# A change to a kernel

A Trainium2 kernel in raw Bass. Each change is traced through the code before it is run; then its result is given, and at the end why.

## The inputs

From the reference program:

~~~python
kernel_name = 'mk_macaron_d1_jaxref_r8_05fe4f'
~~~

The reference program's inputs, by name, type and shape:

~~~text
L0_attn_x: float32 [8, 512, 128]
L0_attn_Wq: float32 [128, 128]
L0_attn_Wk: float32 [128, 64]
L0_attn_Wv: float32 [128, 64]
L0_attn_Wo: float32 [128, 128]
L0_attn_head_scales: float32 [8]
L0_attn_head_dirs: float32 [8, 3]
L0_ffn_gate_w: float32 [16, 128]
L0_ffn_w1: float32 [16, 128, 512]
L0_ffn_w2: float32 [16, 512, 128]
~~~

## The kernel

This version passes the check below. Parts that the changes do not touch are left out, as marked.

~~~python
from contextlib import ExitStack
import numpy as np
import concourse.bass as bass
from concourse import mybir
F32 = mybir.dt.float32
BF16 = mybir.dt.bfloat16
I32 = mybir.dt.int32
ALU = mybir.AluOpType
ACT = mybir.ActivationFunctionType
X = mybir.AxisListType.X
P = 128
B, T, D = 8, 512, 128
TOKENS = B * T
TILES = TOKENS // P
TB = T // P
H, KV, HD = 8, 4, 16
G = H // KV
SINKS = 4
E, FF = 16, 512
# ... lines 20 to 23 left out
FC = FF // P
ROW = D + 4
MEAN, RSTD, WEIGHT, TOKEN = D, D + 1, D + 2, D + 3
NOWHERE = 8000.0
# ... lines 28 to 35 stand in the diff
SINK_FROM = 2
ST = TB - SINK_FROM
def constants():
    p = np.arange(P)
    q = np.arange(P)
    tabs, cols = {}, {}
    def add(name, a):
        a = np.ascontiguousarray(a, np.float32).reshape(P, -1)
        tabs[name] = a
        cols[name] = a.shape[1]
    add("ident", np.eye(P))
    inv_freq = (np.float32(1.0) / np.float32(10000.0) ** (np.arange(0, HD, 2, dtype=np.float32) / np.float32(HD))).astype(np.float32)
    pos = (np.arange(TB)[None, :] * P + p[:, None]).astype(np.float32)
    ang = (pos[:, :, None] * inv_freq[None, None, :]).astype(np.float32)
    cos, sin = np.cos(ang), np.sin(ang)
    add("cos", np.concatenate([cos, cos], -1))
    add("sin", np.concatenate([-sin, sin], -1))
    add("descend", np.broadcast_to(E - np.arange(E), (P, E)))
# ... lines 54 to 64 stand in the diff
        cols16[name] = tabs16[name].shape[1]
    addh("identb", np.eye(P))
    prev = np.where(p[None, :] > q[:, None], 0.0, MASKED)
    own = np.where(p[None, :] <= q[:, None], 0.0, MASKED)
    addh("window", np.concatenate([prev, own], 1))
    addh("turned_window", np.concatenate([prev.T, own.T], 1))
# ... lines 71 to 85 left out
class Count:
    def __init__(self, sem):
        self.sem, self.base, self.local, self.turn = sem, 0, 0, None
    def enter(self, turn, per):
        self.base, self.local, self.turn, self.per = self.value(), 0, turn, per
    def leave(self, turns):
        assert self.local == self.per, (self.sem, self.local, self.per)
        self.base, self.local, self.turn = self.base + turns * self.per, 0, None
# ... lines 94 to 99 left out
class Bank:
    def __init__(self):
        self.last = None
    def take(self, eng, i, sem, reads, wait=lambda eng, s, value: eng.wait_ge(s, value)):
        if self.last is not None:
            s, value, at = self.last
            v = value(at if isinstance(at, int) == isinstance(i, int) else i - 1)
            if not isinstance(v, int) or v > 0:
                wait(eng, s, v)
        self.last = (sem, reads, i)
# ... lines 110 to 112 left out
def macaron(nc, x, Wq, Wk, Wv, Wo, head_scales, head_dirs, gate_w, w1, w2, out):
# ... lines 114 to 127 left out
    with ctx:
        def sb(name, shape, dt=F32):
            return ctx.enter_context(nc.sbuf_tensor(name, shape, dt))
        def sem(name):
            return ctx.enter_context(nc.semaphore(name))
        cft = sb("cft", [P, cf.shape[1]])
        cht = sb("cht", [P, ch.shape[1]], BF16)
        tab = {k: cft[:, a:b] for k, (a, b) in at.items()}
        tab16 = {k: cht[:, a:b] for k, (a, b) in ath.items()}
        ident, identb = tab["ident"], tab16["identb"]
# ... lines 138 to 161 left out
        lexp = sb("lexp", [P, TB, E])
        lsum = sb("lsum", [P, TB])
        cand = sb("cand", [P, TB, E])
        first = sb("first", [P, TB])
        onehot = sb("onehot", [P, TB, E], BF16)
        place = sb("place", [P, TB, E])
        base = sb("base", [P, E])
        slot = sb("slot", [P, TB])
# ... lines 170 to 173 left out
        pay = [sb(f"pay{i}", [P, TB, ROW]) for i in range(PAYS)]
# ... lines 175 to 182 left out
        astats = sb("astats", [P, TB, 6])
        amv = sb("amv", [P, TB, 2])
        aveps = sb("aveps", [P, TB])
        arstd = sb("arstd", [P, TB])
        anbias = sb("anbias", [P, TB])
        an = sb("an", [P, TB, D])
# ... lines 189 to 193 left out
        qk = [sb(f"qk{i}", [P, TB, HEADS, RG]) for i in range(3)]
        rtmp = sb("rtmp", [P, TB, H + KV, HD])
        dprod = sb("dprod", [P, TB, H, 3])
        dsum = sb("dsum", [P, TB, H])
        dscaled = sb("dscaled", [P, TB, H])
        qkT = sb("qkT", [P, TB, 3 * P])
        qnT = [sb(f"qnT{i}", [P, G, P]) for i in range(2)]
        ksink = sb("ksink", [P, KV * SINKS])
# ... lines 202 to 211 stand in the diff
        on = sb("on", [P, D])
        oT = sb("oT", [P, P])
        sc = [ctx.enter_context(nc.psum_tensor(f"sc{i}", [P, 2, 512], F32)) for i in range(2)]
# ... lines 215 to 220 stand in the diff
        fresh_out = [sem("fresh_out0"), sem("fresh_out1")]
        x_in = [sem("x_in0"), sem("x_in1")]
        x_copied = sem("x_copied")
        x1_in = sem("x1_in")
# ... lines 225 to 228 left out
        vec_chain = sem("vec_chain")
# ... lines 230 to 241 left out
        r_exp = sem("r_exp")
        r_onehot = sem("r_onehot")
        r_rank = sem("r_rank")
        r_based = sem("r_based")
        r_slots = sem("r_slots")
        r_payx = sem("r_payx")
        scattered = [sem(f"scattered{i}") for i in range(PAYS)]
# ... lines 249 to 258 left out
        a_var = sem("a_var")
        a_rstd = sem("a_rstd")
        a_shift = sem("a_shift")
        a_xn = sem("a_xn")
# ... lines 263 to 269 left out
        a_vs = sem("a_vs")
        a_vsink = sem("a_vsink")
# ... lines 272 to 274 left out
        s_ready = sem("s_ready")
        s_maxed = sem("s_maxed")
        sink_ready = sem("sink_ready")
        nm_ready = sem("nm_ready")
# ... lines 279 to 288 stand in the diff
        u_copied = sem("u_copied")
        u_turned = sem("u_turned")
        o_normed = sem("o_normed")
        o_turned = sem("o_turned")
        o_copied = sem("o_copied")
# ... lines 294 to 296 left out
        def wait(eng, s, value):
            if not isinstance(value, int) or value > 0:
                eng.wait_ge(s, value)
# ... lines 300 to 305 left out
        def has(i, n):
            return not isinstance(i, int) or 0 <= i < n
# ... lines 308 to 332 left out
        HALVES = (range(0, TB // 2), range(TB // 2, TB))
        LAST = 2 * B - 1
# ... lines 335 to 345 left out
        def sink_tile(b, t):
            return b * ST + t - SINK_FROM
        block = ctx.enter_context(nc.Block())
        @block.sync
        def _(sp):
# ... lines 351 to 410 left out
            for b in range(B):
                wait(sp, x1_in, 16 * b)
                sp.dma_start(xall[:, TB * b:TB * (b + 1), :], x1_b[b]).then_inc(x1_in, 16)
# ... lines 414 to 422 left out
        def _(pe):
            mm, turn = nc.tensor.matmul, nc.tensor.transpose
            bank4, bank5, bank6, bank7 = Bank(), Bank(), Bank(), Bank()
            def warm(n, into=sc[1][:, 1, :]):
                for _ in range(n):
                    mm(into, identb, cht[:, 0:512], start=True, stop=True)
            pe.wait_ge(tables_in, 48)
            bank6.take(pe, 0, gw_copied, lambda i: 1)
            turn(b6[:, 0:E], gw[:, :], ident[0:E, 0:E]).then_inc(gw_turned, 1)
            def r_turn(g, i, g_of, bank, ps, normed, ts=range(TB)):
                bank.take(pe, i, r_xnT, lambda i: g_of(i) + 1)
                for t in ts:
                    pe.wait_ge(r_xn, normed + (t + 1))
                    last = turn(ps[:, P * t:P * (t + 1)], xn[:, t, :], ident)
                last.then_inc(r_turned, 1)
            def r_logit(g, i, g_of, bank, ps, ts=range(TB)):
                pe.wait_ge(r_xnT, g + 1)
                bank.take(pe, i, r_diff, lambda i: g_of(i) + 1)
                for t in ts:
                    last = mm(ps[:, E * t:E * (t + 1)], xnT[:, t, :], gwT[:, :], start=(t == ts[0]), stop=(t == ts[-1]), skip_group_check=True)
                last.then_inc(r_logits, 1)
# ... lines 444 to 450 stand in the diff
                              onehot[:, ts[0] + t:ts[0] + t + 1, :].to_broadcast([P, n - t, E]), start=False, stop=(t == n - 1), skip_group_check=True)
                last.then_inc(r_rank, 1)
            def route_step(k):
                if has(k + 1, B):
                    r_turn(k + 1, k, lambda i: i + 1, bank4, b4, (k + 1) * TB)
# ... lines 456 to 461 left out
            def experts(phase):
                g0 = PAIRS * phase
                def turn_in(p):
                    g = p + g0
                    wait(pe, e_rows, (max(g - 2, g0) if isinstance(p, int) else g - 2) * PC)
                    for c in range(PC):
                        pe.wait_ge(e_xn, g * PC + (c + 1))
                        last = turn(b4[:, P * c:P * (c + 1)] if c < 4 else b5[:, 0:P], en[:, c, :], ident)
                    last.then_inc(e_turned, 1)
# ... lines 471 to 479 left out
                def down(p, a):
# ... lines 481 to 483 left out
                    for f in range(FC):
                        pe.wait_ge(e_gelu, (g * 2 + a) * FC + f + 1)
                        last = mm(yps[a], w2s[a][:, f, :], hT[a][:, f, :], start=(f == 0), stop=(f == FC - 1))
                    last.then_inc(e_yps[a], 1)
                def turn_back(p):
# ... lines 489 to 495 left out
                    for c in range(PC):
                        last = turn(b4[:, P * c:P * (c + 1)] if c < 4 else b5[:, 0:P], yT[:, c, :], ident)
# ... lines 498 to 531 left out
            def a_turn(bb, b):
                bank6.take(pe, b, a_xnT, lambda b: b + 4)
                for t in range(TB):
                    pe.wait_ge(a_xn, bb * TB + (t + 1))
                    last = turn(b6[:, P * t:P * (t + 1)], an[:, t, :], ident)
                last.then_inc(a_turned, 1)
            def a_project(bb, b, half):
                pe.wait_ge(a_xnT, bb + 1)
                bank6.take(pe, b, a_qkv_copied, lambda b: (b + 2) * 2 + half + 1)
                for u in range(2):
                    last = mm(b6[:, 2 * D * u:2 * D * (u + 1)], anT[:, 2 * half + u, :], wqkv[:, :],
                              start=(u == 0), stop=(u == 1), skip_group_check=True)
                last.then_inc(a_qkv, 1)
            def turn_qk(n, t, bb, b, d):
                pe.wait_ge(a_bent, bb + 1)
                bank4.take(pe, b, qk_copied, lambda b: b * TB + d + 1)
                for i in range(3):
                    last = turn(b4[:, P * i:P * (i + 1)], qk[bb % 3][:, t, KV * i:KV * (i + 1), :].rearrange("p h c -> p (h c)"), ident)
                last.then_inc(qk_turned, 1)
            def turn_qn(n, t, b):
                pe.wait_ge(nm_ready, n + 1)
                bank6.take(pe, b, qn_copied, lambda b: b * TB + t + 1)
                for g in range(G):
                    last = turn(b6[:, P * g:P * (g + 1)], qk[b % 3][:, t, KV * g:KV * (g + 1), :].rearrange("p h c -> p (h c)"), ident)
                last.then_inc(qn_turned, 1)
            def masks(n, t, h, maxed):
# ... lines 558 to 560 left out
                for jj in range(2):
                    bank = sc[h][:, jj, :].rearrange("p (b g q) -> p b g q", b=2, g=G)
                    mm(bank[:, lo:], identb, table[:, lo:].unsqueeze(2).to_broadcast([P, 2 - lo, G, P]),
                       start=True, stop=False, skip_group_check=True)
            def score(t, j, g):
                lo = 0 if t else P
                rows_j = slice(RG * j, RG * j + HD)
                bank = sc[j // 2][:, j % 2, :].rearrange("p (g k) -> p g k", g=G)
# ... lines 569 to 571 left out
            def turned_score(t, j, kb):
                rows_j = slice(RG * j, RG * j + HD + 1)
                bank = sc[j // 2][:, j % 2, :].rearrange("p (b g q) -> p b g q", b=2, g=G)
                return mm(bank[:, kb], qkT[rows_j, t - 1 + kb, G * P:], qnT[t % 2][rows_j], start=False, stop=(kb == 1), skip_group_check=True)
            def both_scores(c, tc, k, t, h):
                fresh_half, old_half = has(c, TILES), has(k, TILES)
                if old_half:
                    pe.wait_ge(qn_copied, k + 1)
# ... lines 580 to 585 left out
                for i in range(2):
# ... lines 587 to 591 left out
                    for jj in range(2):
                        if old_half and (i or t):
                            last_t = turned_score(t, 2 * (1 - h) + jj, i)
                            if i and jj:
# ... lines 596 to 614 stand in the diff
                wait(pe, u_copied, n)
                wait(pe, o_normed, n)
                pe.wait_ge(st_exp, n * 2 + 2)
                first = 0 if t else 1
                for kb in range(first, 2):
                    for j in range(KV):
                        last = mm(b5[2 * HD * j:2 * HD * (j + 1), 0:G * P], vaug[:, t - 1 + kb, j, :],
                                  probs[t % 2][:, j, kb].rearrange("p g q -> p (g q)"),
                                  start=(kb == first), stop=(t < SINK_FROM and kb == 1), skip_group_check=True)
# ... lines 624 to 641 stand in the diff
                mm(b7[:, 0:D], oT[:, :], wo[:, :], start=True, stop=True).then_inc(wo_ready, 1)
            def step(b):
                for t in range(TB):
                    k = b * TB + t
                    c, d, e, f = k + 1, k + 2, k - 1, k - 2
                    tc, td, te = (t + 1) % TB, (t + 2) % TB, (t - 1) % TB
                    be, bd = b + (t - 1) // TB, b + (t + 2) // TB
                    both_scores(c, tc, k - 1, te, 0)
                    if has(k, TILES):
                        turn_qn(k, t, b)
                    if has(f, TILES):
# ... lines 653 to 687 stand in the diff
                r_logit(full, B, lambda i: full, bank7, b7)
                turn_sums(TILES - 2)
                values(TILES - 1, TB - 1)
                sink_product(TB - 1, B - 1)
# ... lines 692 to 712 left out
            bank4.drain(pe, 0)
            bank6.drain(pe, 0)
            bank7.drain(pe, 0)
            experts(1)
        @block.scalar
        def _(act):
            act.wait_ge(gw_turned, 1)
            nc.scalar.copy(gwT[:, :], b6[:, 0:E]).then_inc(gw_copied, 1)
            def normalise(n0, dst, r, nb, done, which=range(TB)):
                for t in which:
                    nc.scalar.activation(dst[:, t, :], tiles(n0 + t, 1).rearrange("p a d -> p (a d)"), ACT.Identity,
                                         scale=r[:, t:t + 1], bias=nb[:, t:t + 1]).then_inc(done, 1)
# ... lines 725 to 727 left out
            def r_copy(g, ps=b4, ts=range(TB)):
                act.wait_ge(r_turned, g + 1)
                wait(act, r_logits, min(g, LAST))
                nc.scalar.copy(xnT[:, ts[0]:ts[-1] + 1].rearrange("p t c -> p (t c)"), ps[:, P * ts[0]:P * (ts[-1] + 1)]).then_inc(r_xnT, 1)
            def r_exps(g, ts=range(TB)):
                act.wait_ge(r_diff, g + 1)
                some = slice(ts[0], ts[-1] + 1)
# ... lines 735 to 750 left out
            def experts(phase):
# ... lines 752 to 759 left out
                def y_copy(p, a):
# ... lines 761 to 763 left out
                    nc.scalar.copy(yT[:, :, HALF * a:HALF * (a + 1)], yps[a].rearrange("p (c q) -> p c q", c=PC)).then_inc(e_yT[a], 1)
# ... lines 765 to 775 left out
            act.wait_ge(sinks_cleared, 1)
            def a_norm_wait(bb):
                wait_apart(act, a_turned, bb)
                wait_apart(act, a_shift, bb + 1)
            def qkv_copy(bb, half):
                act.wait_ge(a_qkv, bb * 2 + half + 1)
                wait(act, a_roped, bb * 2)
                ps = b6[:, :].rearrange("p (u h d) -> p u h d", u=2, d=HD)
                nc.scalar.copy(qkv[:, 2 * half:2 * half + 2], ps[:, :, 0:H + KV])
                nc.scalar.copy(vall[:, bass.ds(bb * TB + 2 * half, 2)].rearrange("p u k d -> p u (k d)"),
                               b6[:, :].rearrange("p (u c) -> p u c", u=2)[:, :, D + KV * HD:]).then_inc(a_qkv_copied, 1)
            def sums_copy(f):
# ... lines 788 to 802 stand in the diff
            def qn_copy(k, t):
                act.wait_ge(qn_turned, k + 1)
                nc.scalar.copy(qnT[t % 2][:].rearrange("p g q -> p (g q)"), b6[:, 0:G * P]).then_inc(qn_copied, 1)
            def exps(k, t, h):
                act.wait_ge(st_ready, k * 2 + h + 1)
                wait(act, pv_ready, k - 1)
                if t:
                    nc.scalar.activation(probs[t % 2][:, 2 * h:2 * h + 2].rearrange("p j b g q -> p j (b g q)"),
                                         sc[h][:], ACT.Exp).then_inc(st_exp, 1)
# ... lines 812 to 822 stand in the diff
                nc.scalar.copy(anT[:].rearrange("p t c -> p (t c)"), b6[:, :]).then_inc(a_xnT, 1)
# ... lines 824 to 840 stand in the diff
                        r_norm_wait(b - 1 + B)
# ... lines 842 to 867 stand in the diff
                exps(TILES - 1, TB - 1, 1)
                r_exps(LAST - 1)
                r_pay(B - 2)
                r_norm_wait(LAST)
                normalise((B - 1) * TB, xn, rstd[1], nbias, r_xn, HALVES[0])
                out_copy(TILES - 2)
                r_copy(LAST, turned, HALVES[0])
# ... lines 875 to 878 left out
                r_norm_wait(LAST + 1)
# ... lines 880 to 888 left out
        def _(dve):
            v = nc.vector
            chain = Count(vec_chain)
            def link(ins, wait=wait):
                ins.then_inc(vec_chain, 1)
                wait(dve, vec_chain, chain.up())
            def mark(ins):
                ins.then_inc(vec_chain, 1)
                return chain.up()
            def need(value):
                wait(dve, vec_chain, value)
            def fresh_ranks():
                v.tensor_copy(base[:, :], tab["base"])
                link(v.tensor_copy(tok_now[:, :], tab["token"]))
            def means(n0, st, m, ve, done, ts=range(TB)):
                some = slice(ts[0], ts[-1] + 1)
                for t in ts:
                    ins = v.bn_stats(st[:, t, :], tiles(n0 + t, 1).rearrange("p a d -> p (a d)"))
                link(ins, wait_apart)
                for t in ts:
                    ins = v.bn_aggr(m[:, t, :], st[:, t, :])
                link(ins)
                v.tensor_scalar(ve[:, some], m[:, some, 1], EPS, None, ALU.add).then_inc(done, 1)
            def shift(m, r, nb, done, ts=range(TB)):
                some = slice(ts[0], ts[-1] + 1)
                v.scalar_tensor_tensor(nb[:, some], m[:, some, 0], -1.0, r[:, some], ALU.mult, ALU.mult).then_inc(done, 1)
            def r_shift_of(g, s, ts=range(TB)):
                dve.wait_ge(r_rstd, g + 1)
                wait(dve, r_xn, min(g, LAST) * TB)
                shift(mv[s], rstd[s], nbias, r_shift, ts)
            def r_route(g, s, n, before, ps, ts=range(TB)):
                n_ts, some = len(ts), slice(ts[0], ts[-1] + 1)
# ... lines 921 to 924 left out
                v.tensor_tensor(ldiff[:, some], logits, lmax[:, some].unsqueeze(2).to_broadcast([P, n_ts, E]), ALU.subtract).then_inc(r_diff, 1)
                dve.wait_ge(r_diff, g + 1)
                candidates = mark(v.scalar_tensor_tensor(cand[:, some], ldiff[:, some], 0.0, tab["descend"].unsqueeze(1).to_broadcast([P, n_ts, E]), ALU.is_equal, ALU.mult))
                need(candidates)
                chosen = mark(v.tensor_reduce(first[:, some], cand[:, some], X, ALU.max))
                need(chosen)
                v.tensor_tensor(onehot[:, some], cand[:, some], first[:, some].unsqueeze(2).to_broadcast([P, n_ts, E]), ALU.is_equal).then_inc(r_onehot, 1)
                wait(dve, scattered[s], before)
                v.tensor_copy(pay[s][:, some, MEAN], mv[n][:, some, 0])
# ... lines 934 to 959 stand in the diff
            r_means(0)
            dve.wait_ge(tables_in, 48)
            fresh_ranks()
            r_shift_of(0, 0)
# ... lines 964 to 978 left out
            def experts(phase):
                g0 = PAIRS * phase
                def norm(p):
# ... lines 982 to 984 left out
                    for c in range(PC):
                        r = rows[:, bass.ds(p, 1), c, :].rearrange("p a w -> p (a w)")
                        v.tensor_scalar(en[:, c, :], r[:, 0:D], r[:, MEAN:MEAN + 1], r[:, RSTD:RSTD + 1], ALU.subtract, ALU.mult).then_inc(e_xn, 1)
                def copy_in(p):
# ... lines 989 to 992 left out
                    v.tensor_copy(enT[:, 4, :], b5[:, 0:P]).then_inc(e_xT, 1)
                def add_back(p, u, before):
# ... lines 995 to 999 left out
                    for c in range(PC):
                        v.scalar_tensor_tensor(yrow[u][:, c, :], b4[:, P * c:P * (c + 1)] if c < 4 else b5[:, 0:P],
                                               r[:, c, WEIGHT:WEIGHT + 1], r[:, c, 0:D], ALU.mult, ALU.add).then_inc(e_rows, 1)
# ... lines 1003 to 1012 left out
            v.tensor_scalar(hs4[:], hs[:, :].rearrange("p (j g) -> p g j", g=G), 1.0 / SCALE, None, ALU.mult).then_inc(weights_scaled, 1)
            dve.wait_ge(weights_scaled, 1)
            fresh_ranks()
            def maxima(n, t, h):
                wait_apart(dve, s_ready, n * 2 + h + 1)
                if not h:
                    wait(dve, nm_ready, n)
                lo = 0 if t else P
                table = tab16["window1" if t == 1 else "window"]
                for i in range(H // 2):
                    jj, g = i // G, i % G
                    head = KV * g + 2 * h + jj
# ... lines 1025 to 1031 stand in the diff
                if t >= SINK_FROM:
                    dve.wait_ge(sink_ready, sink_tile(b, t) + 1)
                    link(v.tensor_reduce(nsink[:, :], sinks, X, ALU.max, negate=True))
# ... lines 1035 to 1048 stand in the diff
                q3 = qk[bb % 3][:, :, 0:H, 0:3]
                d4 = dirs[:].unsqueeze(1).to_broadcast([P, TB, H, 3])
                link(v.tensor_tensor(dprod[:], q3, d4, ALU.mult))
                link(v.tensor_reduce(dsum[:], dprod[:], X, ALU.add))
                link(v.tensor_tensor(dscaled[:], dsum[:], hs4[:].rearrange("p g j -> p (g j)").unsqueeze(1).to_broadcast([P, TB, H]), ALU.mult))
                link(v.tensor_tensor(dprod[:], dscaled[:].unsqueeze(3).to_broadcast([P, TB, H, 3]), d4, ALU.mult))
                v.tensor_tensor(q3, q3, dprod[:], ALU.add).then_inc(a_bent, 1)
            def add(n):
                dve.wait_ge(wo_ready, n + 1)
                xf = tiles(n, 1).rearrange("p a d -> p (a d)")
                v.tensor_tensor(xf, b7[:, 0:D], xf, ALU.add).then_inc(x_added, 1)
            def output(n):
                dve.wait_ge(u_turned, n + 1)
                o5 = b5[:, G * P:2 * G * P].rearrange("p (g j u d) -> p g j u d", g=G, u=2, d=HD)
                link(v.reciprocal(rden[:], o5[:, :, :, 1, 0]))
                wait(dve, o_turned, n)
                v.tensor_tensor(on[:, :].rearrange("p (j g d) -> p g j d", g=G, d=HD), o5[:, :, :, 0],
                                rden[:].unsqueeze(3).to_broadcast([P, G, KV, HD]), ALU.mult).then_inc(o_normed, 1)
            def r_means_half(h):
# ... lines 1068 to 1113 stand in the diff
                        add(f)
                if b == B - 1:
                    r_means_half(0)
            def closing():
# ... lines 1118 to 1124 left out
                r_route(LAST, (B - 1) % PAYS, 1, scattered_of(B - 1)[1], logits, ts=HALVES[0])
                add(TILES - 1)
                r_means_half(1)
                r_place(LAST, (B - 1) % PAYS, ranks, HALVES[0])
# ... lines 1129 to 1134 stand in the diff
            experts(1)
        @block.gpsimd
        def _(pool):
            gp = nc.gpsimd
            chain = Count(pool_chain)
            def link(ins):
                ins.then_inc(pool_chain, 1)
                pool.wait_ge(pool_chain, chain.up())
            gp.memset(fresh[:, :, 0:TOKEN], 0.0).then_inc(fresh_made, 1)
# ... lines 1144 to 1156 stand in the diff
            def rstds_of_two(g):
                pool.wait_ge(r_var, g + 2)
                gp.tensor_tensor(rstd_b[:, g:g + 2], veps_b[:, g:g + 2], nhalf[:], ALU.pow).then_inc(r_rstd, 2)
            def scatter(g, s, phase, which=range(TB)):
                wait_apart(pool, r_slots, g + 1)
                wait_apart(pool, r_payx, g + 1)
                for t in which:
                    gp.indirect_dma_start(out=slots_d[phase], out_offset=bass.IndirectOffsetOnAxis(ap=slot_i[s][:, t:t + 1], axis=0),
                                          in_=pay[s][:, t, :], in_offset=None, bounds_check=E * CAP - 1, oob_is_err=False).then_inc(scattered[s], 16)
# ... lines 1166 to 1185 left out
            def rope(bb, u):
                wait(pool, a_bent, bb)
                wait(pool, qn_turned, (bb - 2) * TB)
                if not u or bb:
                    pool.wait_ge(a_qkv_copied, bb * 2 + u + 1)
                    rotate(gp, link, u, bb)
            def step(b):
                for t in range(TB):
                    k = b * TB + t
                    d = k + 2
                    if t < 3 and 0 <= b - 3:
                        scatter(b - 3 + B, (b - 3) % PAYS, 1, (t + 1,))
                    if t == 3 and isinstance(b, int) and b == 1:
# ... lines 1199 to 1206 stand in the diff
                    if t == 2 and has(b + 2, B):
                        wait(pool, nm_ready, k + 2)
                        rope(b + 2, 1)
                    if t == 3 and has(b - 2, B):
                        scatter(b - 2 + B, (b - 2) % PAYS, 1, (0,) if b < B - 1 else range(TB))
                    if has(d, TILES):
                        pool.wait_ge(a_qkv_copied, (b + (t + 2) // TB) * 2 + 2)
                        wait(pool, pv_ready, k)
                        gp.tensor_copy(vaug[:, (t + 2) % TB, :, 0:HD], vall[:, bass.ds(d, 1)].rearrange("p a k d -> p (a k) d")).then_inc(v_copied, 1)
            def rstds_of_half(h):
                ts = HALVES[h]
                pool.wait_ge(r_var, LAST + h + 1)
                gp.tensor_tensor(rstd[1][:, ts[0]:ts[-1] + 1], veps[1][:, ts[0]:ts[-1] + 1], nhalf[:, 0, ts[0]:ts[-1] + 1], ALU.pow).then_inc(r_rstd, 1)
            def closing():
                rstds_of_half(0)
                scatter(LAST - 1, (B - 2) % PAYS, 1, (0, 1, 2))
                rstds_of_half(1)
# ... lines 1224 to 1229 stand in the diff
            pool.wait_ge(out_written, 16 * B)
            experts(1)
_INS = ["L0_attn_x", "L0_attn_Wq", "L0_attn_Wk", "L0_attn_Wv", "L0_attn_Wo", "L0_attn_head_scales", "L0_attn_head_dirs",
        "L0_ffn_gate_w", "L0_ffn_w1", "L0_ffn_w2"]
# ... lines 1234 to 1248 left out
~~~

## The check

Each version is built for the chip and then run in the instruction-level simulator with its race detector on. The run must end, and the outputs must be finite and agree with the reference within bounds. A version can fail by a data race, a semaphore race, a deadlock, NaN or inf, wrong values, a read of memory that it has not written, or a refusal by the build. The simulator fills memory that was never written with NaN and refuses most reads of bytes that still belong to an earlier tile.

## Change 1, to the kernel above

~~~diff
--- before.py
+++ after.py
@@ -28,8 +28,6 @@
 EPS = 1e-5
 SCALE = 0.25
 MASKED = -1e30
-SG = 32
-SR = G * SG
 PAYS = 4
 RG = P // KV
 HEADS = H + KV
@@ -54,11 +52,12 @@
     add("base", np.broadcast_to(np.arange(E) * CAP - 1, (P, E)))
     add("token", np.arange(TB)[None, :] * P + p[:, None])
     row = np.arange(P)[:, None]
-    sink_of = np.where(np.arange(SR) % SG < KV * SINKS, np.arange(SR) % SINKS, -1)
-    own_kv = (row % SG // SINKS) == np.arange(KV)[None, :]
+    sink_of = np.where(p % RG < SINKS, p % RG, -1)
+    own_kv = (row // RG == np.arange(KV)[None, :]) & (row % RG < SINKS)
     add("own_kv", np.broadcast_to(own_kv[:, :, None], (P, KV, 2 * HD)))
     add("repeat", sink_of[None, :] == row)
     add("sink_rows", np.repeat((row // RG == np.arange(KV)[None, :]) & (row % RG < HD), SINKS, 1))
+    add("sink_rows1", np.repeat((row // RG == np.arange(KV)[None, :]) & (row % RG <= HD), SINKS, 1))
     tabs16, cols16 = {}, {}
     def addh(name, a):
         tabs16[name] = np.ascontiguousarray(a, np.float32).reshape(P, -1)
@@ -202,10 +201,9 @@
         mx = sb("mx", [P, H])
         junk = sb("junk", [P, H, 2 * P], BF16)
         nsink = sb("nsink", [P, H])
-        psd = sb("psd", [P, H, SINKS])
-        psk = [sb(f"psk{i}", [P, G, SG]) for i in range(2)]
-        pskT = [sb(f"pskT{i}", [SR, G, P]) for i in range(2)]
-        vsink = sb("vsink", [SR, P])
+        ksinkb = sb("ksinkb", [P, KV, RG])
+        psT = [sb(f"psT{i}", [P, G * P]) for i in range(2)]
+        vsink = [sb(f"vsink{i}", [P, P]) for i in range(2)]
         probs = [sb(f"probs{i}", [P, KV, 2, G, P]) for i in range(2)]
         ou = sb("ou", [P, G, P])
         rden = sb("rden", [P, G, KV])
@@ -215,6 +213,7 @@
         b4, b5, b6, b7 = (ctx.enter_context(nc.psum_tensor(f"b{i}", [P, 512], F32)) for i in (4, 5, 6, 7))
         hid = [sc[0][:, 0, 0:CAP], sc[0][:, 1, 0:CAP], sc[1][:, 0, 0:CAP], sc[1][:, 1, 0:CAP]]
         yps = [b6[:, 0:CAP], b7[:, 0:CAP]]
+        b7s = b7[:, 2 * D:2 * D + H * SINKS]
         tables_in = sem("tables_in")
         weights_in = sem("weights_in")
         fresh_made = sem("fresh_made")
@@ -279,10 +278,8 @@
         qn_turned = sem("qn_turned")
         qn_copied = sem("qn_copied")
         sinks_cleared = sem("sinks_cleared")
-        ps_diff = sem("ps_diff")
+        ps_ready = sem("ps_ready")
         ps_exp = sem("ps_exp")
-        ps_turned = sem("ps_turned")
-        ps_copied = sem("ps_copied")
         st_ready = sem("st_ready")
         st_exp = sem("st_exp")
         pv_ready = sem("pv_ready")
@@ -444,7 +441,8 @@
             def r_ranks(g, i, g_of, bank, ps, ts=range(TB)):
                 n = len(ts)
                 pe.wait_ge(r_onehot, g + 1)
-                bank.take(pe, i, r_based, lambda i: g_of(i) + 1)
+                if bank is not None:
+                    bank.take(pe, i, r_based, lambda i: g_of(i) + 1)
                 mm(ps[:, 0:n * E], tab16["upto"], onehot[:, ts[0]:ts[0] + n].rearrange("p t e -> p (t e)"), start=True, stop=False, skip_group_check=True)
                 for t in range(n):
                     last = mm(ps[:, E * (t + 1):E * (n + 1)].rearrange("p (t e) -> p t e", e=E), tab16["ones"],
@@ -596,19 +594,19 @@
                                 last_t.then_inc(st_ready, 1)
             def sink_scores(t, b):
                 pe.wait_ge(a_ksink, b + 1)
-                bank7.take(pe, b, ps_diff, lambda b: sink_tile(b, t) + 1)
+                bank7.take(pe, b, nm_ready, lambda b: b * TB + t + 1)
                 for g in range(G):
-                    last = mm(b7[:, KV * SINKS * g:KV * SINKS * (g + 1)], qkT[:, t, P * g:P * (g + 1)], ksink[:, :],
+                    last = mm(b7s[:, KV * SINKS * g:KV * SINKS * (g + 1)], qkT[:, t, P * g:P * (g + 1)], ksink[:, :],
                               start=(g == 0), stop=(g == G - 1), skip_group_check=True)
                 last.then_inc(sink_ready, 1)
-            def turn_sinks(t, b):
-                pe.wait_ge(ps_exp, sink_tile(b, t) + 1)
-                bank6.take(pe, b, ps_copied, lambda b: sink_tile(b, t) + 1)
-                turn(b6[0:SR, 0:P], psk[t % 2][:].rearrange("p g r -> p (g r)"), ident).then_inc(ps_turned, 1)
+            def turned_sinks(k, t, b):
+                pe.wait_ge(qn_copied, k + 1)
+                bank4.take(pe, b, ps_exp, lambda b: sink_tile(b, t) + 1)
+                mm(b4[:, 0:G * P], ksinkb[:, :, :].rearrange("p j s -> p (j s)"), qnT[t % 2][:].rearrange("p g q -> p (g q)"), start=True, stop=True).then_inc(ps_ready, 1)
             def sink_values(b):
-                bank7.take(pe, b, a_vsink, lambda b: b + 1, wait_apart)
+                bank7.take(pe, b, a_vsink, lambda b: b + 1)
                 pe.wait_ge(v_copied, b * TB + 1)
-                mm(b7[0:SR, 0:P], tab["repeat"][0:SINKS, :],
+                mm(b7[:, 0:P], tab["repeat"][0:SINKS, :],
                    vaug[0:SINKS, 0].rearrange("p j c -> p (j c)"), start=True, stop=True).then_inc(a_vs, 1)
             def values(n, t):
                 pe.wait_ge(v_copied, n + 1)
@@ -624,18 +622,21 @@
                 if t < SINK_FROM:
                     last.then_inc(pv_ready, 1)
             def sink_product(t, bb):
-                pe.wait_ge(ps_copied, sink_tile(bb, t) + 1)
+                pe.wait_ge(ps_exp, sink_tile(bb, t) + 1)
                 pe.wait_ge(a_vsink, bb + 1)
-                mm(b5[:, 0:G * P], vsink[:, :], pskT[t % 2][:].rearrange("r g q -> r (g q)"), start=False, stop=True, skip_group_check=True).then_inc(pv_ready, 1)
+                mm(b5[:, 0:G * P], vsink[bb % 2][:, :], psT[t % 2][:, :], start=False, stop=True, skip_group_check=True).then_inc(pv_ready, 1)
             def turn_sums(n):
                 pe.wait_ge(u_copied, n + 1)
                 for g in range(G):
                     last = turn(b5[:, P * (G + g):P * (G + g + 1)], ou[:, g, :], ident)
                 last.then_inc(u_turned, 1)
-            def turn_out(n, b, d):
+            def turn_out(n, b, d, t=0):
                 pe.wait_ge(o_normed, n + 1)
-                bank4.take(pe, b, o_copied, lambda b: b * TB + d + 1)
-                turn(b4[:, 0:P], on[:, :], ident).then_inc(o_turned, 1)
+                if t >= SINK_FROM:
+                    pe.wait_ge(o_copied, n)
+                else:
+                    bank4.take(pe, b, o_copied, lambda b: b * TB + d + 1)
+                turn(b4[:, 3 * P:4 * P], on[:, :], ident).then_inc(o_turned, 1)
             def project(n, b, d):
                 pe.wait_ge(o_copied, n + 1)
                 bank7.take(pe, b, x_added, lambda b: b * TB + d + 1)
@@ -653,35 +654,35 @@
                         turn_sums(f)
                     if has(d, TILES):
                         turn_qk(d, td, bd, b, t + 2)
-                    if t == 1 and has(b, B):
+                    if t == 0 and has(b, B):
                         sink_values(b)
                     if has(c, TILES) and tc >= SINK_FROM:
                         sink_scores(tc, b)
+                    if t == 1 and has(b - 2, B):
+                        r_ranks(b - 2 + B, b, None, None, b7)
                     both_scores(c, tc, k, t, 1)
                     if has(k, TILES) and t >= SINK_FROM:
-                        turn_sinks(t, b)
+                        turned_sinks(k, t, b)
+                    if has(f, TILES):
+                        turn_out(f, b, t - 2, t)
                     if has(e, TILES):
                         values(e, te)
+                    if t == 2 and has(b + 3, B):
+                        a_turn(b + 3, b)
+                        if b < -1:
+                            warm(2 if b == -3 else 5)
                     if t == 0 and has(b - 2, B):
                         r_logit(b - 2 + B, b, lambda i: i - 2 + B, bank7, b7)
-                    if has(f, TILES):
-                        turn_out(f, b, t - 2)
-                    if t == 2 and has(b - 2, B):
-                        r_ranks(b - 2 + B, b, lambda i: i - 2 + B, bank7, b7)
+                    if t < 2 and has(b + 2, B):
+                        a_project(b + 2, b, t)
+                        if t == 1 and b == -2:
+                            warm(5)
                     if has(e, TILES) and te >= SINK_FROM:
                         sink_product(te, be)
+                    if has(f, TILES):
+                        project(f, b, t - 2)
                     if t == 3 and has(b - 1, B):
                         r_turn(b - 1 + B, b, lambda i: i - 1 + B, bank4, b4, (b - 1 + B) * TB)
-                    if has(f, TILES):
-                        project(f, b, t - 2)
-                    if t == 3 and has(b + 3, B):
-                        a_turn(b + 3, b)
-                        if isinstance(b, int) and b < -1:
-                            warm(2 if b == -3 else 5)
-                    if t < 2 and has(b + 2, B):
-                        a_project(b + 2, b, t)
-                        if t == 1 and isinstance(b, int) and b == -2:
-                            warm(5)
             def closing():
                 full, late = LAST - 1, (LAST, LAST + 1)
                 both_scores(TILES, 0, TILES - 1, TB - 1, 0)
@@ -788,15 +789,10 @@
                 act.wait_ge(pv_ready, f + 1)
                 wait(act, u_turned, f)
                 nc.scalar.copy(ou[:].rearrange("p g q -> p (g q)"), b5[:, 0:G * P]).then_inc(u_copied, 1)
-            def sinks_copy(k, t, b):
-                act.wait_ge(ps_turned, sink_tile(b, t) + 1)
-                wait(act, pv_ready, k - 1)
-                nc.scalar.copy(pskT[t % 2][0:SG, 0, :], b6[0:SG, 0:P])
-                nc.scalar.copy(pskT[t % 2][SG:SR, 1, :], b6[SG:SR, 0:P]).then_inc(ps_copied, 1)
             def out_copy(f):
                 act.wait_ge(o_turned, f + 1)
                 wait(act, wo_ready, f)
-                nc.scalar.copy(oT[:, :], b4[:, 0:P]).then_inc(o_copied, 1)
+                nc.scalar.copy(oT[:, :], b4[:, 3 * P:4 * P]).then_inc(o_copied, 1)
             def qk_copy(d, td):
                 act.wait_ge(qk_turned, d + 1)
                 nc.scalar.copy(qkT[:, td, :], b4[:, 0:3 * P]).then_inc(qk_copied, 1)
@@ -812,11 +808,10 @@
                 else:
                     nc.scalar.activation(probs[0][:, 2 * h:2 * h + 2, 1].rearrange("p j g q -> p j (g q)"),
                                          sc[h][:, :, G * P:2 * G * P], ACT.Exp).then_inc(st_exp, 1)
-            def sink_exps(tc, b):
-                act.wait_ge(ps_diff, sink_tile(b, tc) + 1)
-                wait(act, ps_turned, sink_tile(b, tc) - 1)
-                nc.scalar.activation(psk[tc % 2][:, :, 0:KV * SINKS],
-                                     psd[:].rearrange("p (g k) s -> p g (k s)", g=G), ACT.Exp).then_inc(ps_exp, 1)
+            def sink_exps(k, t, b):
+                act.wait_ge(ps_ready, sink_tile(b, t) + 1)
+                wait(act, pv_ready, k - 1)
+                nc.scalar.activation(psT[t % 2][:, :], b4[:, 0:G * P], ACT.Exp).then_inc(ps_exp, 1)
             def anT_copy(bb):
                 act.wait_ge(a_turned, bb + 1)
                 wait(act, a_qkv, bb * 2)
@@ -824,17 +819,19 @@
             def step(b):
                 for t in range(TB):
                     k = b * TB + t
-                    c, d, e, f = k + 1, k + 2, k - 1, k - 2
-                    tc, td, te = (t + 1) % TB, (t + 2) % TB, (t - 1) % TB
+                    d, e, f = k + 2, k - 1, k - 2
+                    td, te = (t + 2) % TB, (t - 1) % TB
                     if has(f, TILES):
                         sums_copy(f)
+                    if t == 0 and has(b - 2, B):
+                        r_copy(b - 2 + B)
                     if has(e, TILES):
                         exps(e, te, 1)
                     if has(k, TILES):
                         qn_copy(k, t)
                     if has(d, TILES):
                         qk_copy(d, td)
-                    if t == 2 and has(b + 3, B):
+                    if t == 1 and has(b + 3, B) and b > -2:
                         a_norm_wait(b + 3)
                         normalise((b + 3) * TB, an, arstd, anbias, a_xn, (0, 1))
                     if t == 3 and has(b - 1, B):
@@ -842,26 +839,24 @@
                         normalise((b - 1) * TB, xn, rstd[0], nbias, r_xn, (0, 1))
                     if has(k, TILES):
                         exps(k, t, 0)
-                    if has(k, TILES) and t >= SINK_FROM:
-                        sinks_copy(k, t, b)
                     if has(f, TILES):
                         out_copy(f)
+                    if has(k, TILES) and t >= SINK_FROM:
+                        sink_exps(k, t, b)
+                    if t == 2 and has(b + 3, B):
+                        anT_copy(b + 3)
+                    if t < 2 and has(b + 2, B):
+                        qkv_copy(b + 2, t)
+                    if t == 1 and has(b + 3, B):
+                        if b <= -2:
+                            a_norm_wait(b + 3)
+                            normalise((b + 3) * TB, an, arstd, anbias, a_xn, (0, 1))
+                        normalise((b + 3) * TB, an, arstd, anbias, a_xn, (2, 3))
                     if t == 3 and has(b - 1, B):
                         normalise((b - 1) * TB, xn, rstd[0], nbias, r_xn, (2, 3))
                     if t == 0 and has(b - 2, B):
                         r_exps(b - 2 + B)
-                    if t == 3 and has(b + 3, B):
-                        anT_copy(b + 3)
-                    if t == 2 and has(b + 3, B):
-                        normalise((b + 3) * TB, an, arstd, anbias, a_xn, (2, 3))
-                    if has(c, TILES) and tc >= SINK_FROM:
-                        sink_exps(tc, b)
-                    if t == 0 and has(b - 2, B):
                         r_pay(b - 2)
-                    if t == 3 and has(b - 1, B):
-                        r_copy(b - 1 + B)
-                    if t < 2 and has(b + 2, B):
-                        qkv_copy(b + 2, t)
             def closing():
                 turned = sc[1][:, 0, :]
                 sums_copy(TILES - 2)
@@ -934,26 +929,29 @@
                 v.tensor_copy(pay[s][:, some, RSTD], rstd[n][:, some])
                 v.tensor_copy(pay[s][:, some, TOKEN], tok_now[:, some])
                 v.tensor_scalar(tok_now[:, some], tok_now[:, some], float(T), None, ALU.add)
-            def r_place(g, s, ps=b7, ts=range(TB)):
+            def r_places(g, ps=b7, ts=range(TB)):
                 n_ts, some = len(ts), slice(ts[0], ts[-1] + 1)
+                dve.wait_ge(r_rank, g + 1)
+                link(v.tensor_tensor(place[:, some], ps[:, 0:n_ts * E].rearrange("p (t e) -> p t e", e=E),
+                                     base[:, :].unsqueeze(1).to_broadcast([P, n_ts, E]), ALU.add))
+                v.tensor_tensor(base[:, :], ps[:, n_ts * E:(n_ts + 1) * E], base[:, :], ALU.add).then_inc(r_based, 1)
+            def r_slot(g, s, ts=range(TB)):
+                some = slice(ts[0], ts[-1] + 1)
+                own = mark(v.tensor_tensor(place[:, some], place[:, some], onehot[:, some], ALU.mult))
                 dve.wait_ge(r_exp, g + 1)
                 mark(v.tensor_reduce(lsum[:, some], lexp[:, some], X, ALU.add))
-                dve.wait_ge(r_rank, g + 1)
-                placed = mark(v.tensor_tensor(place[:, some], ps[:, 0:n_ts * E].rearrange("p (t e) -> p t e", e=E),
-                                              base[:, :].unsqueeze(1).to_broadcast([P, n_ts, E]), ALU.add))
                 v.tensor_scalar(limit[:, some], first[:, some], -float(CAP), float((E + 1) * CAP), ALU.mult, ALU.add)
-                need(placed)
-                own = mark(v.tensor_tensor(place[:, some], place[:, some], onehot[:, some], ALU.mult))
-                v.tensor_tensor(base[:, :], ps[:, n_ts * E:(n_ts + 1) * E], base[:, :], ALU.add).then_inc(r_based, 1)
-                doubled = mark(v.tensor_scalar(lsum[:, some], lsum[:, some], 2.0, None, ALU.mult))
                 need(own)
                 slotted = mark(v.tensor_reduce(slot[:, some], place[:, some], X, ALU.add))
-                need(doubled)
-                v.reciprocal(pay[s][:, some, WEIGHT], lsum[:, some])
+                doubled = mark(v.tensor_scalar(lsum[:, some], lsum[:, some], 2.0, None, ALU.mult))
                 need(slotted)
                 link(v.tensor_tensor(valid[:, some], slot[:, some], limit[:, some], ALU.is_lt))
+                v.reciprocal(pay[s][:, some, WEIGHT], lsum[:, some])
                 link(v.scalar_tensor_tensor(slot[:, some], slot[:, some], NOWHERE, valid[:, some], ALU.subtract, ALU.mult))
                 v.tensor_scalar(slot_i[s][:, some], slot[:, some], NOWHERE, None, ALU.add).then_inc(r_slots, 1)
+            def r_place(g, s, ps=b7, ts=range(TB)):
+                r_places(g, ps, ts)
+                r_slot(g, s, ts)
             def r_means(k):
                 dve.wait_ge(x_in[k % 2], 16 * (k // 2 + 1))
                 means(k * TB, stats, mv[k], veps[k], r_var)
@@ -1025,7 +1023,7 @@
                     ins = v.tensor_tensor_reduce(junk[:, head, lo:], sc[h][:, jj, 2 * P * g + lo:2 * P * (g + 1)], table[:, lo:],
                                                  scale=1.0, scalar=MASKED, op0=ALU.add, op1=ALU.max, accum_out=mx[:, head:head + 1])
                 ins.then_inc(s_maxed, 1)
-            sinks = b7[:, 0:H * SINKS].rearrange("p (h s) -> p h s", s=SINKS)
+            sinks = b7s.rearrange("p (h s) -> p h s", s=SINKS)
             def least(n, t, b):
                 dve.wait_ge(s_maxed, n * 2 + 2)
                 nm = qk[b % 3][:, t, 0:H, HD]
@@ -1035,14 +1033,13 @@
                     v.scalar_tensor_tensor(nm, mx[:, :], -1.0, nsink[:, :], ALU.mult, ALU.min).then_inc(nm_ready, 1)
                 else:
                     v.tensor_scalar(nm, mx[:, :], -1.0, None, ALU.mult).then_inc(nm_ready, 1)
-            def sink_diff(n, t, b):
-                dve.wait_ge(nm_ready, n + 1)
-                wait(dve, ps_exp, sink_tile(b, t))
-                v.tensor_tensor(psd[:], sinks, qk[b % 3][:, t, 0:H, HD:HD + 1].to_broadcast([P, H, SINKS]), ALU.add).then_inc(ps_diff, 1)
             def sink_keys(b):
                 dve.wait_ge(qk_copied, b * TB + 1)
                 wait(dve, sink_ready, b * ST)
-                v.tensor_tensor(ksink[:, :].rearrange("p (j s) -> p j s", s=SINKS), qkT[:, 0, G * P:G * P + SINKS].unsqueeze(1).to_broadcast([P, KV, SINKS]),
+                wait(dve, ps_ready, b * ST)
+                k0 = qkT[:, 0, G * P:G * P + SINKS].unsqueeze(1).to_broadcast([P, KV, SINKS])
+                v.tensor_tensor(ksinkb[:, :, 0:SINKS], k0, tab["sink_rows1"].rearrange("p (j s) -> p j s", s=SINKS), ALU.mult)
+                v.tensor_tensor(ksink[:, :].rearrange("p (j s) -> p j s", s=SINKS), k0,
                                 tab["sink_rows"].rearrange("p (j s) -> p j s", s=SINKS), ALU.mult).then_inc(a_ksink, 1)
             def bend(bb):
                 dve.wait_ge(a_roped, bb * 2 + 2)
@@ -1068,46 +1065,49 @@
                 dve.wait_ge(x_added, (B - 1) * TB + HALVES[h][-1] + 1)
                 dve.wait_ge(r_xn, LAST * TB)
                 means((B - 1) * TB, stats, mv[1], veps[1], r_var, HALVES[h])
+            def a_means(bb):
+                dve.wait_ge(x1_in, (bb + 1) * 16)
+                wait(dve, a_xn, bb * TB)
+                means(bb * TB, astats, amv, aveps, a_var)
+            def sink_rows_of(b):
+                dve.wait_ge(a_vs, b + 1)
+                wait(dve, pv_ready, (b - 1) * TB)
+                v.tensor_tensor(vsink[b % 2][:, :], b7[:, 0:P], tab["own_kv"], ALU.mult).then_inc(a_vsink, 1)
             def step(b):
                 for t in range(TB):
                     k = b * TB + t
                     c, f = k + 1, k - 2
-                    if t == 2 and has(b + 3, B):
+                    tc = (t + 1) % TB
+                    if t == 0 and has(b + 3, B):
                         dve.wait_ge(a_rstd, b + 4)
                         shift(amv, arstd, anbias, a_shift)
-                    if t == 1 and has(b, B):
-                        dve.wait_ge(a_vs, b + 1)
-                        wait(dve, pv_ready, b * TB)
-                        v.tensor_tensor(vsink[:, :], b7[0:SR, 0:P], tab["own_kv"][0:SR, :], ALU.mult).then_inc(a_vsink, 1)
-                    tc = (t + 1) % TB
                     if has(c, TILES):
                         maxima(c, tc, 0)
-                    if t == 3 and has(b - 1, B):
-                        r_shift_of(b - 1 + B, 0)
                     if t == 3 and b == -2:
                         dve.wait_ge(a_qkv_copied, 2)
                         rotate(v, link, 1, 0)
                     if has(f, TILES):
                         output(f)
+                    if t == 0 and has(b, B):
+                        sink_rows_of(b)
+                        sink_keys(b)
+                    if t == 1 and has(b - 2, B):
+                        r_places(b - 2 + B)
+                    if t == 3 and has(b - 1, B):
+                        r_shift_of(b - 1 + B, 0)
                     if t == 3 and has(b + 2, B):
                         bend(b + 2)
-                    if t == 0 and has(b, B):
-                        sink_keys(b)
                     if t == 2 and has(b - 1, B):
                         dve.wait_ge(x_added, b * TB)
                         dve.wait_ge(r_xn, (b - 1 + B) * TB)
                         means((b - 1) * TB, stats, mv[0], veps[0], r_var)
-                    if t == 1 and has(b + 3, B):
-                        dve.wait_ge(x1_in, (b + 4) * 16)
-                        wait(dve, a_xn, (b + 3) * TB)
-                        means((b + 3) * TB, astats, amv, aveps, a_var)
                     if has(c, TILES):
                         maxima(c, tc, 1)
                         least(c, tc, b + (t + 1) // TB)
-                        if tc >= SINK_FROM:
-                            sink_diff(c, tc, b)
-                    if t == 2 and has(b - 2, B):
-                        r_place(b - 2 + B, (b - 2) % PAYS)
+                    if t == 1 and has(b - 2, B):
+                        r_slot(b - 2 + B, (b - 2) % PAYS)
+                    if t == 3 and has(b + 4, B):
+                        a_means(b + 4)
                     if t == 0 and has(b - 2, B):
                         r_route(b - 2 + B, (b - 2) % PAYS, 0, scattered_of(b - 2)[1], b7)
                     if has(f, TILES):
@@ -1129,6 +1129,7 @@
                 r_shift_of(LAST + 1, 1, HALVES[1])
                 r_route(LAST + 1, (B - 1) % PAYS, 1, scattered_of(B - 1)[1], logits, ts=HALVES[1])
                 r_place(LAST + 1, (B - 1) % PAYS, ranks, HALVES[1])
+            a_means(0)
             for b in range(-3, B):
                 step(b)
             closing()
@@ -1144,13 +1145,10 @@
             gp.memset(fresh[:, :, TOKEN], NOWHERE).then_inc(fresh_made, 1)
             link(gp.memset(nhalf[:], -0.5))
             gp.memset(vaug[:, :, :, HD:2 * HD], 1.0)
-            for i in range(2):
-                gp.memset(psk[i][:], 0.0)
-            gp.memset(pskT[0][:], 0.0)
             for i in range(3):
                 link(gp.memset(qk[i][:, :, :, HD:], 0.0))
                 link(gp.memset(qk[i][:, :, H:, HD:HD + 1], 1.0))
-            gp.memset(pskT[1][:], 0.0).then_inc(sinks_cleared, 1)
+            gp.memset(ksinkb[:], 0.0).then_inc(sinks_cleared, 1)
             def rstds(g, ve, r, var, done):
                 pool.wait_ge(var, g + 1)
                 gp.tensor_tensor(r[:, :], ve[:, :], nhalf[:, 0], ALU.pow).then_inc(done, 1)
@@ -1199,8 +1197,8 @@
                         pool.wait_ge(fresh_out[1], 16 * PAIRS)
                     if t == 2 and has(b - 1, B):
                         rstds(b - 1 + B, veps[0], rstd[0], r_var, r_rstd)
-                    if t == 1 and has(b + 3, B):
-                        rstds(b + 3, aveps, arstd, a_var, a_rstd)
+                    if t == 3 and has(b + 4, B):
+                        rstds(b + 4, aveps, arstd, a_var, a_rstd)
                     if t == 1 and has(b + 2, B):
                         wait(pool, nm_ready, k + 2)
                         rope(b + 2, 0)
@@ -1224,6 +1222,7 @@
                 scatter(LAST - 1, (B - 2) % PAYS, 1, (3,))
                 for h in range(2):
                     scatter(LAST + h, (B - 1) % PAYS, 1, HALVES[h])
+            rstds(0, aveps, arstd, a_var, a_rstd)
             for b in range(-3, B):
                 step(b)
             closing()
~~~

### Trace

1. Hunks in order.
   - SG and SR go. `sink_of` and `own_kv` use RG rows, and table `sink_rows1` is new.
   - SBUF: psd, psk, pskT and the single vsink go; ksinkb [P,KV,RG], psT[2] and vsink[2] come.
   - `b7s` names b7 columns 256..287.
   - Semaphores ps_diff, ps_turned and ps_copied go; ps_ready comes.
   - PE: r_ranks may skip its bank claim. sink_scores writes b7s. turned_sinks writes b4[:,0:256]. sink_values writes all rows of b7[:,0:128]. turn_out writes b4[:,384:512]. The step is reordered.
   - ACT: sinks_copy goes, sink_exps reads b4, and out_copy reads the new columns. r_copy moves from t=3 to the next t=0. anT_copy, qkv_copy and normalise move.
   - DVE: r_place splits into r_places and r_slot, sink_diff goes, sink_keys writes ksinkb, and a_means moves to t=3 for b+4 with one call before the loop.
   - Pool: ksinkb is cleared, rstds moves to t=3 for b+4, and one call is made before the loop.

2. New sink operands. RG = 128//4 = 32, so ksinkb flattens to 128 stationary columns. qnT flattened is [128,256]. The output b4[:,0:256] is fp32, 1 KiB, within one bank. `psT` is [128,256], and vsink[i] is a [128,128] stationary operand. ksinkb columns past SINKS are written by `gp.memset(ksinkb[:], 0.0)`. Exp of 0 is 1 there, but those vsink rows are zero through `row % RG < SINKS`. `sink_rows1` takes in row HD, where qk holds 1.0 for keys and the negated maximum for queries, so the shift enters the product. The shapes and values agree.

3. b4 is shared by turned_sinks and an unclaimed turn_out at t≥2. Could PE write b4 while ACT reads it? ACT runs `out_copy(f)` before `sink_exps(k, t, b)`, and out_copy waits for o_turned f+1. The exp therefore starts after that transpose. The next b4 claimant waits for ps_exp, and ACT is strict FIFO, so out_copy is behind it too. This closes on out_copy's wait.

4. Unclaimed r_ranks in b7 at t=1. PE first does sink_scores(2,b), whose claim waits for the previous b7 reader, then the rank matmuls in columns 0..79. Their start clears written bits, not data, so the finished sink scores in 256..287 survive. DVE reads the sinks in least() only after `r_places`, which holds `dve.wait_ge(r_rank, g + 1)`. PE's following project claims b7 through nm_ready b*4+3, which DVE issues after r_places has read b7. No overlap remains.

5. sink_values at t=0 precedes `r_logit` and project. Its claim is released by a_vsink. DVE's `sink_rows_of(b)` comes after output(f) and before maxima(c,tc,1). Output needs turn_sums(f), which PE issues before sink_values. vsink[b%2] is protected by pv_ready (b-1)*4, which covers the last product of b-2. ksinkb waits for ps_ready b*ST, the last use of batch b-1. Both are ordered.

6. r_slot's chain. Let the chain stand at c. own is c+1, the lsum reduce is c+2, limit carries no mark, and `need(own)` waits only c+1. slotted is c+3, then doubled (c+4) reads lsum. No printed wait covers c+2 before doubled. The older order had `need(placed)`, whose value lay above the lsum reduce. So this same-engine read after write has no semaphore, with two Vector instructions between. The Trainium skill's Vector page says DRAIN alone does not make such a read safe, yet one intervening op was measured to remove the staleness. Whether the detector flags it does not follow from the printed lines; it stays a possible race. Reciprocal comes after `link(valid)`, which covers c+4.

7. Attention prologue. a_means(0) before the loop gives a_var=1, and rstds(0) gives a_rstd=1. At b=-3, t=0, shift waits a_rstd ≥ 1: met. At t=3, `has(b + 4, B)` does batch 1 and waits for x1_in 32 and a_xn 4. At t=1 ACT normalises batch 0, all four tiles: met. The last call is b=3, t=3 with batch 7, and b=4, t=0 waits a_rstd ≥ 8: met. PE's a_turn at t=2 follows the normalise at t=1, and anT_copy at t=2 follows a_turn.

8. Moved r_copy, traced by index. PE issues `r_turn(b - 1 + B, ...)` at t=3.
   - b=1: r_turn(8); at b=2, t=0, ACT does r_copy(2-2+8=8). Matches.
   - b=4: r_turn(11); at b=5, t=0, r_copy(11). Matches.
   - b=6: r_turn(13); at b=7, t=0, r_copy(13). Matches.
   - b=7: r_turn(14) at t=3; the copy would fall to b=8, t=0, but `range(-3, B)` ends at 7.
   
   The old line at t=3 with `has(b - 1, B)` did r_copy(14) at b=7. Does closing make it up?

9. ACT's closing. The hunk beginning at old line 842 has 26 lines, so it ends at 867 with `sums_copy(TILES - 2)`. Printed next are `exps(TILES - 1, TB - 1, 1)`, `r_exps(LAST - 1)`, `r_pay(B - 2)`, the norm wait, normalise, out_copy and `r_copy(LAST, turned, HALVES[0])`. The offset is -5 after that hunk (867 to 862) and still -5 at the next (934 to 929), so nothing was inserted between. r_copy(14) is nowhere ahead of r_exps(14).

10. Counts. r_xnT gains one per r_copy: 8 for g=0..7 and 6 for g=8..13, in all 14. PE's closing `r_logit(full, B, ...)` has full = LAST-1 = 14 and waits `pe.wait_ge(r_xnT, g + 1)`, that is 15. ACT reaches `r_exps(LAST - 1)`, which waits r_diff ≥ 15. r_diff 15 comes from DVE's route of batch 14, and that needs the logits PE has not issued. The later ACT increments of r_xnT, from r_copy(LAST) on, are behind r_exps(14). PE waits for ACT, ACT for DVE, DVE for PE. DVE's call lies in left-out lines, but routing batch 14 cannot precede its logits.

11. Remaining places: Pool's scatter of LAST-1 waits for r_slots and stops behind the same ring. qkv_copy and a_project keep matching order at t=0 and t=1.

12. Weighing. The missing r_copy for batch 14 stops the run on every schedule, at the end of the second phase. The lsum read in r_slot is met earlier, but it is a fault only if the detector wants a semaphore across two intervening Vector instructions. The certain fault ranks above the possible one. The forecast is a hang in closing, with a data race on lsum as the second candidate.

Verdict before the run: it deadlocks (chance of passing: 3 in 100).

### Result

The version failed with a data race.

~~~text
RaceCondition: Single-core race (core 0)
READ(lsum) without proper synchronization with prior op WRITE(lsum) which is DVE instruction #45, but this READ is only synchronized with DVE instructions through #44.
Prior Instruction I-4495 : DVE TensorReduce wait:S[r_exp]>=1 out=[dt.float32@lsum_set:[[4, 128], [1, 4]]] in=[dt.float32@lexp_set:[[64, 128], [16, 4], [1, 16]]] op=AluOpType.add axis=AxisListType.X  update:S[vec_chain]++1
Current Instruction I-4499 : DVE TensorScalarPtr out=[dt.float32@lsum_set:[[4, 128], [1, 4]]] in=[dt.float32@lsum_set:[[4, 128], [1, 4]], 2] op0=AluOpType.mult reverse0=False op1=AluOpType.bypass reverse1=False apply_transpose=False is_tensor_scalar_addr=False is_scalar_tensor_tensor=False is_tensor_tensor_scan=False negate_second_output=False  update:S[vec_chain]++1
~~~

## Trying a fix

Step 6 found this: the lsum reduce (#45, I-4495) is read by the doubling (I-4499), while `need(own)` reaches only #44. `need(slotted)` covers both and must come first. Steps 8 to 10 also hold: ACT's closing lacks `r_copy(LAST - 1)`, so that is supplied too.

~~~diff
--- before.py
+++ after.py
@@ -861,4 +861,5 @@
                 turned = sc[1][:, 0, :]
                 sums_copy(TILES - 2)
+                r_copy(LAST - 1)
                 exps(TILES - 1, TB - 1, 1)
                 r_exps(LAST - 1)
@@ -944,6 +945,6 @@
                 need(own)
                 slotted = mark(v.tensor_reduce(slot[:, some], place[:, some], X, ALU.add))
+                need(slotted)
                 doubled = mark(v.tensor_scalar(lsum[:, some], lsum[:, some], 2.0, None, ALU.mult))
-                need(slotted)
                 link(v.tensor_tensor(valid[:, some], slot[:, some], limit[:, some], ALU.is_lt))
                 v.reciprocal(pay[s][:, some, WEIGHT], lsum[:, some])
~~~

The wait on `slotted` counts past the lsum reduce, and `link(valid)` still covers the doubling before the reciprocal; chain totals are unchanged. The added copy finds r_turned 15 and r_logits 14 reachable, and raises r_xnT to the 15 that PE awaits. The main risk is a second race among the reordered bank claims, first met in attention after the old stopping point; the printed orders show none. Chance of passing: 82 in 100.

The patched version passed the check.

The pass confirms that the two hunks together let the run end with no race reported (not run on a chip). The reorder cures the unordered read with a wait already there and adds no semaphore. It gives up issuing `doubled` before the wait on `slotted`; awaiting the reduce's own mark just before `doubled` would also do. The copy in closing was not tested alone, so the predicted hang rests on the count. That count takes the first phase's eight copies and DVE's call that routes batch 14 from left-out lines.

## Why change 1 failed

The rule comes from the message: a read on the same engine needs a wait that reaches the write, or an explicit drain. Before the change, `need(placed)` gave it, since `placed` was marked after the reduce into `lsum`.

The Trainium skill's Vector page agrees that DRAIN does not make such a read safe. It also reports that one intervening DVE op removed the staleness on trn2, and here `limit` and `slotted` intervene. That is an observation, not a guarantee.

The trace in hindsight. Step 6 found the exact pair and the right arithmetic, then left it open: "Whether the detector flags it does not follow from the printed lines; it stays a possible race." That let a measurement of staleness on silicon stand in for the checker's rule. The printed code pointed the other way: the old body held every reader of a marked result behind a `need` or `link` that covered it, and the new body drops that cover for `lsum`.

Step 12 repeats the error by ranking a late hang over a fault it calls "met earlier". The reduce in the message waits for the first batch of routing, far ahead of closing.

Steps 8 to 10 described a second fault, the missing `r_copy` for batch 14. The count bears it out and the patched version supplies the copy, but the hang itself was not run: the race stopped the check first.

To carry over. When a VectorE body is reordered around `mark` and `need`, check for each reader that some wait before it can be met only once its writer has completed. On `vec_chain` that means an awaited value at or above the writer's mark; a wait on another semaphore that covers the writer also serves. Intervening instructions on the same engine do not satisfy this race detector.
